# Score and output-projection PSUM banks in the attention tail, and vector-engine order in the first feed-forward slots

A Trainium2 kernel in raw Bass, reviewed for correctness before it was run.

## The reference

~~~python
import numpy as np
import jax
import jax.numpy as jnp
def _softmax(x, axis=-1):
    return jax.nn.softmax(x, axis=axis)
def _gelu(x):
    return jax.nn.gelu(x, approximate=True)
def _silu(x):
    return jax.nn.silu(x)
def _sigmoid(x):
    return jax.nn.sigmoid(x)
def _layernorm(x, axis=-1, eps=1e-05):
    m = jnp.mean(x, axis=axis, keepdims=True)
    v = jnp.var(x, axis=axis, keepdims=True)
    return (x - m) / jnp.sqrt(v + eps)
def _scatter_add(tgt, idx, src, axis=0):
    return tgt.at[idx].add(src)
def _segment_sum(src, seg, n):
    return jax.ops.segment_sum(src, seg, n)
kernel_name = 'mk_seq_postln_d1_jaxref_r8_c7cab3'
def setup_inputs(seed: int=0):
    np.random.seed(seed)
    _w = jnp.asarray
    def _L0_attn_setup():
        import jax, jax.numpy as jnp
        import numpy as np
        B, S, D = (2, 256, 512)
        NH, NKV = (32, 8)
        HD = D // NH
        N_REP = NH // NKV
        key = jax.random.key(seed)
        ks = jax.random.split(key, 5)
        scale = 0.02
        return {'x': jax.random.normal(ks[0], (B, S, D), dtype=jnp.float32), 'wq': jax.random.normal(ks[1], (D, NH * HD), dtype=jnp.float32) * scale, 'wk': jax.random.normal(ks[2], (D, NKV * HD), dtype=jnp.float32) * scale, 'wv': jax.random.normal(ks[3], (D, NKV * HD), dtype=jnp.float32) * scale, 'wo': jax.random.normal(ks[4], (NH * HD, D), dtype=jnp.float32) * scale}
    _L0_attn_in = _L0_attn_setup()
    def _L0_ffn_setup():
        import jax, jax.numpy as jnp
        import numpy as np
        DIM = 512
        INTER = 1792
        SPARSITY = 32
        RANK = 16
        key = jax.random.key(seed)
        ks = jax.random.split(key, 5)
        B, T = (32, 1)
        x = jax.random.normal(ks[0], (B, T, DIM), dtype=jnp.float32)
        c1_w = jax.random.normal(ks[1], (RANK, DIM), dtype=jnp.float32) * (1.0 / np.sqrt(DIM))
        c2_w = jax.random.normal(ks[2], (INTER, RANK), dtype=jnp.float32) * (1.0 / np.sqrt(RANK))
        w1 = jax.random.normal(ks[3], (INTER, DIM), dtype=jnp.float32) * (1.0 / np.sqrt(DIM))
        w2t = jax.random.normal(ks[4], (INTER, DIM), dtype=jnp.float32) * (1.0 / np.sqrt(INTER))
        return {'x': x, 'c1_w': c1_w, 'c2_w': c2_w, 'w1': w1, 'w2t': w2t}
    _L0_ffn_in = _L0_ffn_setup()
    _d = {'L0_attn_x': _L0_attn_in['x'], 'L0_attn_wq': _L0_attn_in['wq'], 'L0_attn_wk': _L0_attn_in['wk'], 'L0_attn_wv': _L0_attn_in['wv'], 'L0_attn_wo': _L0_attn_in['wo'], 'L0_ffn_c1_w': _L0_ffn_in['c1_w'], 'L0_ffn_c2_w': _L0_ffn_in['c2_w'], 'L0_ffn_w1': _L0_ffn_in['w1'], 'L0_ffn_w2t': _L0_ffn_in['w2t']}
    _x0 = _d['L0_attn_x']
    _d['L0_attn_x'] = jax.random.normal(jax.random.fold_in(jax.random.key(seed), 1), (4, 512, 512), dtype=_x0.dtype)
    del _x0
    return _d
def reference(L0_attn_x, L0_attn_wq, L0_attn_wk, L0_attn_wv, L0_attn_wo, L0_ffn_c1_w, L0_ffn_c2_w, L0_ffn_w1, L0_ffn_w2t):
    def _L0_attn_ref(x, wq, wk, wv, wo):
        import jax, jax.numpy as jnp
        import numpy as np
        B, S, D = (2, 256, 512)
        NH, NKV = (32, 8)
        HD = D // NH
        N_REP = NH // NKV
        bsz, toks, _ = x.shape
        q = (x @ wq).reshape(bsz, toks, NH, HD)
        k = (x @ wk).reshape(bsz, toks, NKV, HD)
        v = (x @ wv).reshape(bsz, toks, NKV, HD)
        qg = q.reshape(bsz, toks, NKV, N_REP, HD)
        scores = jnp.einsum('bqgrd,bkgd->bgrqk', qg, k) / jnp.sqrt(jnp.asarray(HD, x.dtype))
        attn = jax.nn.softmax(scores.astype(jnp.float32), axis=-1).astype(x.dtype)
        out = jnp.einsum('bgrqk,bkgd->bqgrd', attn, v)
        out = out.reshape(bsz, toks, NH * HD)
        return out @ wo
    def _L0_ffn_ref(x, c1_w, c2_w, w1, w2t):
        import jax, jax.numpy as jnp
        import numpy as np
        DIM = 512
        INTER = 1792
        SPARSITY = 32
        RANK = 16
        B, T, M = x.shape
        xf = x.reshape(B * T, M)
        inter = xf @ c1_w.T @ c2_w.T
        n_blocks = INTER // SPARSITY
        blk = inter.reshape(B * T, n_blocks, SPARSITY)
        idx = jnp.argmax(blk, axis=-1) + jnp.arange(0, INTER, SPARSITY)
        w1_g = w1[idx]
        w2_g = w2t[idx]
        h = jax.nn.relu(jnp.einsum('bkm,bm->bk', w1_g, xf))
        out = jnp.einsum('bk,bkm->bm', h, w2_g)
        return out.reshape(B, T, M)
    x = L0_attn_x
    x = _layernorm(x + _L0_attn_ref(x, L0_attn_wq, L0_attn_wk, L0_attn_wv, L0_attn_wo), axis=-1)
    x = _layernorm(x + _L0_ffn_ref(x, L0_ffn_c1_w, L0_ffn_c2_w, L0_ffn_w1, L0_ffn_w2t), axis=-1)
    return x
_drawn_inputs = setup_inputs
def setup_inputs(seed=0):
    import zlib
    import numpy as np
    out = dict(_drawn_inputs(seed))
    spreads = {}
    factors = {'L0_attn_wq': 6.906, 'L0_attn_wk': 6.764, 'L0_attn_wv': 3.314, 'L0_attn_wo': 3.225}
    for name, (base, spread) in spreads.items():
        noise = np.random.default_rng([zlib.crc32(name.encode()), seed]).standard_normal(out[name].shape)
        drawn = base * np.exp(spread * noise) if base else spread * noise
        out[name] = jnp.asarray(drawn.astype(out[name].dtype))
    for name, factor in factors.items():
        out[name] = (out[name] * factor).astype(out[name].dtype)
    return out
~~~

## The kernel before

This version passed the check below.

Parts that the change does not touch are left out, as marked.

~~~python
import concourse.bass as bass
from concourse import mybir
from contextlib import ExitStack
F32 = mybir.dt.float32
F32R = mybir.dt.float32r
BF16 = mybir.dt.bfloat16
ALU = mybir.AluOpType
ACT = mybir.ActivationFunctionType
AX = mybir.AxisListType
P = 128
NB = 4
S = 512
D = 512
NH, NKV = 32, 8
HD = D // NH
REP = NH // NKV
KT = D // P
TT = S // P
KV = NKV * HD
INTER, BLK, RANK = 1792, 32, 16
MT = INTER // P
CH = 448
NC = INTER // CH
EPS = 1e-5
BIG = 3.4028234e38
DMA = 16
STACK = 3 * HD
SHIFT = STACK
ROWS = STACK + 2
VW = 2 * HD
VG = NKV // 2
SUMS = P * S
NU = NB * NKV
WQ = D + 2 * KV
PARTS = 2 * P * (REP + 1) * S
def _scratch(nc, name, n):
    return nc.dram_tensor(name, (n,), F32, kind="Internal").ap()
def _overlays(nc):
    with ExitStack() as ctx:
        sb = lambda name, shape, dt=F32: ctx.enter_context(nc.sbuf_tensor(name, shape, dt))
# ... lines 41 to 46 left out
def _attend(nc, x, xT, w_qkv, wo, c1, c2, w1, dram, overlays, keep, late, passed):
    sums, operands, maxima, rden = dram
    w1_h, w1_l, c1_h, c1_l, c2_s, ident, xt_h, xt_l, u, wo_h, wo_l = keep
    w_raw, w_h, w_l, x_raw, x1, v_rows, parts = overlays
    att_parts2, y0, ps_max = late
    stats, wo_done, added, stat_done, y0_in, stage_out = passed
    att_h, att_l = zip((xt_h[1], xt_l[1]), (xt_h[0], xt_l[0]), att_parts2)
    QR = 5
    AHEAD = 3
    TASKS = REP + 2
    VTASK = TASKS - 1
    LAST = NB * TASKS
    TILES = 16
    NT = NU * TILES
    RING = (AHEAD + 1) * TILES
    LOADS = 8
    PRE = 2 * REP + 5
    FIRST_MAXIMA = 2 * TASKS - 1
    with ExitStack() as ctx:
        sb = lambda name, shape, dt=F32: ctx.enter_context(nc.sbuf_tensor(name, shape, dt))
        sem = lambda name: ctx.enter_context(nc.semaphore(name))
        sems = lambda name, n: [sem(f"{name}{j}") for j in range(n)]
        ps = lambda name, shape: ctx.enter_context(nc.psum_tensor(name, shape, F32))
        v = [sb(f"v{b}", [P, TT, NKV, VW]) for b in range(NB - 1)]
        w1_raw = [sb(f"w1_raw{j}", [P, CH]) for j in range(2)]
        den = sb("den", [P, P])
        v += [sb("v3", [P, TT, NKV, VW])]
        q = [sb(f"q{j}", [P, 2, S], F32R) for j in range(QR)]
        k_ = [sb(f"k{j}", [P, S], F32R) for j in range(QR)]
        neg_max = sb("neg_max", [P, RING])
        max_parts = sb("max_parts", [P, 2, 2, 2, TT], F32R)
        max_rows = [sb(f"max_rows{j}", [P, 32]) for j in range(2)]
        inv_den = sb("inv_den", [P, P])
        with ExitStack() as early:
            x0 = [early.enter_context(nc.sbuf_tensor(f"x_{part}0", [P, KT, S], F32R)) for part in "hl"]
        probs = [sb(f"probs{j}", [P, REP, S]) for j in range(2)]
        stage = [sb(f"stage{j}", [P, S]) for j in range(2)]
        with ExitStack() as late:
            att, inv = [late.enter_context(nc.sbuf_tensor(name, [P, REP, S], F32)) for name in ("att", "inv")]
# ... lines 86 to 92 left out
        projected, high_out, low_out = sem("projected"), sem("high_out"), sem("low_out")
        constants, v_copied, v_turned, v_ready = sem("constants"), sem("v_copied"), sem("v_turned"), sem("v_ready")
        ones_set, v_ones = sem("ones_set"), sem("v_ones")
        pre_in, pre_zero, pre = sem("pre_in"), sem("pre_zero"), sem("pre")
        part_out, unit_in, shift_in = sems("part_out", 2), sems("unit_in", QR), sems("shift_in", QR)
        max_mm, max_red = sem("max_mm"), sem("max_red")
        max_high, max_split, max_turned, max_out = sem("max_high"), sem("max_split"), sem("max_turned"), sems("max_out", 2)
        st_mm, exp_done, pv_done, stage_ready = sem("st_mm"), sem("exp_done"), sem("pv_done"), sem("stage_ready")
        den_in, inverted = sem("den_in"), sem("inverted")
        rden_out, att_in, inv_in = sem("rden_out"), sems("att_in", REP), sems("inv_in", REP)
        att_scaled, att_high, att_split = sem("att_scaled"), sem("att_high"), sem("att_split")
        w1_in, w1_high, w1_low = sems("w1_in", 2), sem("w1_high"), sem("w1_low")
        block = ctx.enter_context(nc.Block())
        def columns(o):
            at = D if o == 0 else (o - 1) * P if o < VTASK else D + KV
            return slice(at, at + P)
        def bank(i):
            return (*ps_st, ps_pv)[i % 4]
        def part(b, o):
            return (REP + 1) * b + o
        def task_taken(eng, i):
            b, o = divmod(i, TASKS)
            if o == VTASK:
                eng.wait_ge(v_ready, b + 1)
            else:
                eng.wait_ge(low_out, part(b, o) + 1)
        def pairs_at(b, o):
            task, pairs = TASKS * b + o - FIRST_MAXIMA, AHEAD * TILES // 2
            twos = pairs - (LAST - FIRST_MAXIMA)
            if task < twos:
                return range(max(2 * task, 0), max(2 * task + 2, 0))
            return range(task + twos, task + twos + 1)
        @block.sync
        def _(sp):
# ... lines 127 to 130 left out
            def load_unit(n):
                j, b, g = n % QR, n // NKV, n % NKV
                if n >= QR:
                    sp.wait_ge(st_mm, TILES * (n - QR + 1))
                elif n == 0:
                    sp.wait_ge(ones_set, 2 * QR)
                if g == 0:
                    sp.wait_ge(part_out[b % 2], (REP + 1) * DMA * (b // 2 + 1))
# ... lines 139 to 174 left out
            def load_reciprocals(b, r):
# ... lines 176 to 179 left out
                src = rden[at:at + NH * S].rearrange("(g r o t) -> r g o t", g=NKV, r=REP, o=1)
                sp.dma_start(inv[:, r], src[r].broadcast_to([NKV, HD, S])).then_inc(inv_in[r], DMA)
            w_v = w_qkv.rearrange("(k p) n -> p k n", p=P)
            for o in range(TASKS):
# ... lines 184 to 196 left out
            for n in range(NU):
# ... lines 198 to 210 left out
                if n == NU - 3:
                    sp.wait_ge(st_mm, TILES * (NU - 3))
                    sp.dma_start(y0[:], x[0:S * D].rearrange("(t p d) -> p t d", t=TT, p=P)).then_inc(y0_in, DMA)
            store_unit(NU - 1)
            sp.wait_ge(rden_out, DMA * (NB - 1))
        @block.gpsimd
        def _(pool):
            nc.gpsimd.memset(ident[:], 0.0).then_inc(constants, 1)
            pool.wait_ge(constants, 1)
            nc.gpsimd.affine_select(out=ident[:], in_=ident[:], compare_op=ALU.not_equal, fill=1.0, base=0,
                                    pattern=[[-1, P]], channel_multiplier=1).then_inc(constants, 1)
            for b in range(NB):
                nc.gpsimd.memset(v[b][:, :, :, HD:VW], 1.0).then_inc(v_ones, 1)
# ... lines 224 to 233 left out
            def load_shift(n):
                pool.wait_ge(max_out[n % 2], DMA * (n // 2 + 1))
                src = shift(n).rearrange("(a h w) -> a h w", a=2, h=2)
                if n >= QR:
                    pool.wait_ge(st_mm, TILES * (n - QR + 1))
                for a in range(2):
                    pool.dma_start(q[n % QR][64 * a + SHIFT:64 * a + SHIFT + 2].rearrange("p j t -> p (j t)").bitcast(F32),
                                   src[a]).then_inc(shift_in[n % QR], DMA)
            def load_raw():
                pool.wait_ge(projected, LAST)
# ... lines 244 to 261 left out
            def low_raw():
                pool.wait_ge(pre, REP + 2)
                for r in range(REP):
                    nc.gpsimd.tensor_tensor(wo_l[:, r], wo_raw[:, r], wo_h[:, r].bitcast(F32),
                                            ALU.subtract).then_inc(pre, 1)
                nc.gpsimd.tensor_tensor(c1_h[:, :, 3 * RANK:4 * RANK], c1_raw[:], c1_h[:, :, :RANK].bitcast(F32),
                                        ALU.subtract).then_inc(pre, 1)
            def split_c2():
                nc.gpsimd.tensor_copy(c2_s[:], c2_raw[:]).then_inc(pre, 1)
                pool.wait_ge(pre, PRE - 1)
                nc.gpsimd.tensor_tensor(c2_s[:RANK], c2_raw[:RANK], c2_s[:RANK].bitcast(F32),
                                        ALU.subtract).then_inc(pre, 1)
                pool.wait_ge(pre, PRE)
            w1_v = w1.rearrange("(k p) n -> p k n", p=P)
# ... lines 276 to 280 left out
            def split_w1(i):
# ... lines 282 to 289 left out
                nc.gpsimd.tensor_tensor(w1_l[:, k, c * CH:(c + 1) * CH], w1_raw[i % 2][:],
                                        w1_h[:, k, c * CH:(c + 1) * CH].bitcast(F32),
                                        ALU.subtract).then_inc(w1_low, 1)
            def scale(b, r):
                pool.wait_ge(att_in[r], DMA * (b + 1))
# ... lines 295 to 302 left out
            def high_max(n):
                at = n % (AHEAD + 1) * TILES
                src = neg_max[:, at:at + TILES].rearrange("p (t j a) -> p a j t", t=TT, j=2)
                pool.wait_ge(max_red, TILES // 2 * (n + 1))
                if n:
                    pool.wait_ge(max_turned, n)
                nc.gpsimd.tensor_copy(max_parts[:, :, 0], src).then_inc(max_high, 1)
            def low_max(n):
# ... lines 311 to 313 left out
                nc.gpsimd.tensor_tensor(max_parts[:, :, 1], src, max_parts[:, :, 0].bitcast(F32),
                                        ALU.subtract).then_inc(max_split, 1)
            for b in range(NB):
                for o in range(REP + 1):
# ... lines 318 to 356 left out
        def _(act):
# ... lines 358 to 396 left out
                    take_task(b, o)
                    if b + 1 < NB and 1 <= o <= KT:
                        high_x(b + 1, o - 1)
            for n in range(NU):
                for kt in range(TT):
                    for r in range(REP):
                        i = (n * TT + kt) * REP + r
                        if r == 3 and kt == 0 and n:
                            take_sums(n - 1)
                        act.wait_ge(st_mm, i + 1)
                        if r == 0 and n * TT + kt >= 2:
                            act.wait_ge(pv_done, n * TT + kt - 1)
                        nc.scalar.activation(probs[kt % 2][:, r], ps_st[i % 3][:], ACT.Exp,
                                             scale=float(HD) ** -0.5).then_inc(exp_done, 1)
            take_sums(NU - 1)
        @block.vector
        def _(dve):
            def low_w(o):
                dve.wait_ge(w_high, o + 1)
                nc.vector.tensor_tensor(w_l[:, :, columns(o)], w_raw[:, :, columns(o)],
                                        w_h[:, :, columns(o)].bitcast(F32), ALU.subtract).then_inc(w_split, 1)
            def low_x(b, k):
                dve.wait_ge(x_high, KT * b + k + 1)
                nc.vector.tensor_tensor(x_l[b][:, k], x_raw[:, k], x_h[b][:, k].bitcast(F32),
                                        ALU.subtract).then_inc(x_low, 1)
            def low_task(b, o):
                i, m = TASKS * b + o, part(b, o)
# ... lines 424 to 426 left out
                nc.vector.tensor_tensor(parts[b % 2][:, o, 1], bank(i)[:], parts[b % 2][:, o, 0].bitcast(F32),
                                        ALU.subtract).then_inc(low_out, 1)
            def take_v(b):
                dve.wait_ge(v_turned, b + 1)
# ... lines 431 to 433 left out
            def row_max(pair):
                dve.wait_ge(max_mm, 2 * (pair + 1))
                at = 2 * pair % RING
                nc.vector.tensor_reduce(neg_max[:, at:at + 2], ps_max[pair % 2][:], AX.X, ALU.max,
                                        negate=True).then_inc(max_red, 1)
            def turn_max(n):
                dve.wait_ge(max_split, n + 1)
                if n >= 2:
                    dve.wait_ge(max_out[n % 2], DMA * (n // 2))
                nc.vector.transpose(max_rows[n % 2][:], max_parts[:].rearrange("p a h j t -> p (a h j t)").bitcast(F32)
                                    ).then_inc(max_turned, 1)
            def invert(b):
                dve.wait_ge(den_in, DMA * (b + 1))
                if b:
                    dve.wait_ge(rden_out, DMA * b)
                nc.vector.reciprocal(inv_den[:], den[:]).then_inc(inverted, 1)
            def add_residual(t):
                dve.wait_ge(wo_done, t + 1)
                nc.vector.tensor_tensor(y0[:, t], ps_max[t // 2][:, t % 2], y0[:, t], ALU.add).then_inc(added, 1)
                dve.wait_ge(added, t + 1)
                nc.vector.bn_stats(stats[:, t], y0[:, t]).then_inc(stat_done, 1)
            low_w(0)
            for k in range(KT):
                low_x(0, k)
            for o in range(1, 4):
                low_w(o)
            low_task(0, 0)
            low_w(4)
            low_task(0, 1)
            low_w(5)
            for j in range(QR):
                for a in range(2):
                    nc.vector.memset(k_[j][64 * a + 32:64 * a + 64].bitcast(F32), 1.0).then_inc(ones_set, 1)
            for o in range(2, VTASK):
                low_task(0, o)
# ... lines 469 to 501 left out
        def _(pe):
            def project(b, o):
# ... lines 504 to 508 left out
                for k in range(KT):
                    if o == 0:
                        pe.wait_ge(x_low, KT * b + k + 1)
                    for n in range(3):
                        last = nc.tensor.matmul(bank(i)[:], (w_h, w_l, w_h)[n][:, k, columns(o)],
                                                (x_h, x_h, x_l)[n][b][:, k], start=(k == 0 and n == 0),
                                                stop=(k == KT - 1 and n == 2))
                last.then_inc(projected, 1)
            def turn_v(b):
                pe.wait_ge(v_copied, b + 1)
                if b == 0:
                    pe.wait_ge(constants, 2)
                for t in range(TT):
                    last = nc.tensor.transpose(bank(TASKS * b + VTASK)[:, t * P:(t + 1) * P],
                                               v_rows[:, t * P:(t + 1) * P], ident[:])
                last.then_inc(v_turned, 1)
            def scores(tile):
                if tile >= NT:
                    return
                n, i = divmod(tile, TILES)
                t, j, a = i // 4, i // 2 % 2, i % 2
                if i == 0:
                    pe.wait_ge(unit_in[n % QR], LOADS * DMA * (n // QR + 1))
                if a == 0 and tile >= 4:
                    pe.wait_ge(max_red, tile // 2 - 1)
                nc.tensor.matmul(ps_max[tile // 2 % 2][:, a], q[n % QR][64 * a:64 * a + STACK, j, t * P:(t + 1) * P],
                                 k_[n % QR][64 * a:64 * a + STACK, :], start=True, stop=True).then_inc(max_mm, 1)
            def scores_t(n, kt, r):
                i = (n * TT + kt) * REP + r
                if kt == 0 and r == 0:
                    pe.wait_ge(shift_in[n % QR], 2 * DMA * (n // QR + 1))
                if i < 3:
                    task_taken(pe, max(j for j in range(LAST) if j % 4 == i))
                else:
                    pe.wait_ge(exp_done, i - 2)
                a, j = r % 2, r // 2
                nc.tensor.matmul(ps_st[i % 3][:], k_[n % QR][64 * a:64 * a + ROWS, kt * P:(kt + 1) * P],
                                 q[n % QR][64 * a:64 * a + ROWS, j, :], start=True, stop=True).then_inc(st_mm, 1)
            def weigh(n, kt):
                b, g = divmod(n, NKV)
                pe.wait_ge(exp_done, (n * TT + kt + 1) * REP)
                if kt == 0 and n:
                    pe.wait_ge(stage_ready, n)
                elif kt == 0:
                    task_taken(pe, LAST - 1)
                    pe.wait_ge(v_ready, NB)
                    pe.wait_ge(v_ones, NB)
                for r in range(REP):
                    last = nc.tensor.matmul(ps_pv[32 * r:32 * r + VW], v[b][:, kt, g], probs[kt % 2][:, r],
                                            start=(kt == 0), stop=(kt == TT - 1))
                last.then_inc(pv_done, 1)
            def project_out(part_):
                t, third = divmod(part_, 3)
                if part_ == 0:
                    pe.wait_ge(max_red, NT // 2)
                    pe.wait_ge(pre, PRE)
                    pe.wait_ge(att_split, REP)
                for i in range(4 * third, 4 * third + 4):
                    r, (a, w) = i // 3, ((att_h, wo_h), (att_h, wo_l), (att_l, wo_h))[i % 3]
                    last = nc.tensor.matmul(ps_max[t // 2][:, t % 2], a[0][:, r, t * P:(t + 1) * P], w[:, r],
                                            start=(i == 0), stop=(i == 11))
                if third == 2:
                    last.then_inc(wo_done, 1)
            for o in range(TASKS):
                project(0, o)
            for b in range(1, NB):
                for o in range(TASKS):
                    project(b, o)
                    if o == 0:
                        turn_v(b - 1)
                    for pair in pairs_at(b, o):
                        scores(2 * pair)
                        scores(2 * pair + 1)
            turn_v(NB - 1)
            for n in range(NU):
                for kt in range(TT):
                    step = n * TT + kt
                    ahead = 4 * step + AHEAD * TILES
                    scores_t(n, kt, 0)
                    scores_t(n, kt, 1)
                    scores(ahead)
                    scores(ahead + 1)
                    scores_t(n, kt, 2)
                    if step:
                        weigh(*divmod(step - 1, TT))
                    scores_t(n, kt, 3)
                    scores(ahead + 2)
                    scores(ahead + 3)
                    if n >= NU - AHEAD:
                        project_out(step - TT * (NU - AHEAD))
            weigh(NU - 1, TT - 1)
def _feed_forward(nc, x, x1, out, w2, w2_late, sums, rden, keep, late, passed):
    w1_h, w1_l, c1_h, c1_l, c2_s, ident, xt_h, xt_l, u, wo_h, wo_l = keep
    U = TT
    W2_OWN = MT - REP
    marks = lambda m: TT + 1 + m
    late_rows = lambda t: TT + 1 + MT + t
    att_parts2, y0, pairs = late
    stats, wo_done, added, stat_done, y0_in, stage_out = passed
    att_h, att_l = zip((xt_h[1], xt_l[1]), (xt_h[0], xt_l[0]), att_parts2, (xt_h[1], xt_l[1]))
    with ExitStack() as ctx:
        sb = lambda name, shape, dt=F32: ctx.enter_context(nc.sbuf_tensor(name, shape, dt))
        sem = lambda name: ctx.enter_context(nc.semaphore(name))
        ps = lambda name, shape, dt=F32: ctx.enter_context(nc.psum_tensor(name, shape, dt))
        with ExitStack() as under:
            w2_raw = under.enter_context(nc.sbuf_tensor("w2_raw", [P, W2_OWN, D], F32))
# ... lines 615 to 618 left out
        with ExitStack() as under:
            att = under.enter_context(nc.sbuf_tensor("att3", [P, REP, D], F32))
        w2_h = sb("w2_h", [P, W2_OWN, D], F32R)
        den, inv_den = sb("den_last", [P, P]), sb("inv_den_last", [P, P])
        with ExitStack() as under:
            inv = under.enter_context(nc.sbuf_tensor("inv3", [P, REP, D], F32))
# ... lines 625 to 668 left out
        FRONT = [*range(TT), U, marks(0), marks(1)]
        ORDER = [(0, s) for s in FRONT]
        ORDER += [step for b in range(NB) for m in range(MT) for step in slot_steps(b, m)]
        def w2_tile(own, late, m):
            return own[:, W2_OWN - 1 - m] if m < W2_OWN else late[:, m - W2_OWN]
        def number(b, s):
            return ORDER.index((b, s))
        def prep_bank(b, s):
            return ps_prep[number(b, s) % 2]
        @block.sync
        def _(sp):
            def load_x(b, t):
                i = (b - 1) * TT + t
                if i >= 2:
                    bb, tt = divmod(i - 2, TT)
                    sp.wait_ge(prep_mm, number(bb + 1, tt) + 1)
                sp.wait_ge(x1_out[b], DMA)
                sp.wait_ge(att_scaled, REP)
                sp.dma_start(x_sb[t % 2][:], x1[(b * TT + t) * P * D:(b * TT + t + 1) * P * D].rearrange(
                    "(p d) -> p d", p=P)).then_inc(x_in[t % 2], DMA)
            def load_w2(m):
                if m >= 2:
                    sp.wait_ge(wo_done, TT * (NB - 1))
                if m >= W2_OWN:
                    sp.wait_ge(prep_mm, number(0, late_rows(TT - 1)) + 1)
                sp.dma_start(w2_tile(w2_raw, w2_late, m), w2[m * P:(m + 1) * P]).then_inc(w2_in[m], DMA)
            def load_att():
# ... lines 696 to 714 left out
            for j in range(2):
                sp.wait_ge(stage_out[j], NU // 2 * DMA)
            sp.dma_start(den[:], last.rearrange("(n h d q t) -> n h d q t", n=NH, h=2, d=HD, t=P)[:, 1, 0]
                         ).then_inc(den_in, DMA)
# ... lines 719 to 752 left out
        def _(pool):
            nc.gpsimd.memset(neg_half[:], -0.5).then_inc(constants, 1)
            def low_w2(m):
                pool.wait_ge(w2_high, m + 1)
                nc.gpsimd.tensor_tensor(w2_tile(w2_l, wo_l, m), w2_tile(w2_raw, w2_late, m),
                                        w2_tile(w2_h, wo_h, m).bitcast(F32), ALU.subtract).then_inc(w2_low, 1)
            def low_g(b, m):
                i = b * MT + m
# ... lines 761 to 763 left out
                nc.gpsimd.tensor_tensor(g_l[m % 2][:], picked[m % 2][:], g_h[m % 2][:].bitcast(F32),
                                        ALU.subtract).then_inc(g_ready, 1)
            def root(round_):
                pool.wait_ge(var_ready, round_ + 1)
# ... lines 768 to 783 left out
            def mark(i):
                pool.wait_ge(reached_ready, i + 1)
                pool.wait_ge(mask_t_ready, i)
                nc.gpsimd.tensor_tensor(marked[:], reached[:, :, 1:], reached[:, :, :BLK], ALU.subtract
                                        ).then_inc(marks_ready, 1)
            pool.wait_ge(constants, 1)
            root(0)
            for j in range(2):
                pool.wait_ge(stage_out[j], NU // 2 * DMA)
            nc.gpsimd.memset(gate[:], BIG).then_inc(constants, 1)
            nc.gpsimd.memset(reached[:, :, 0:1], 0.0).then_inc(constants, 1)
            pool.wait_ge(constants, 3)
            nc.gpsimd.memset(gate[:, :, 0:1], -BIG).then_inc(constants, 1)
            root(1)
            low_w2(0)
# ... lines 799 to 880 left out
        def _(dve):
            def step(b, s):
                n, bank = number(b, s), prep_bank(b, s)
                dve.wait_ge(prep_mm, n + 1)
                if s < TT:
# ... lines 886 to 893 left out
                    dve.wait_ge(prep_half, (TT + 1) * b + s + 1)
                    nc.vector.tensor_tensor(dst[1], src, dst[0].bitcast(F32), ALU.subtract).then_inc(prep_done, 1)
                elif s > marks(MT - 1):
                    t = s - late_rows(0)
                    dve.wait_ge(y_in[0], DMA)
                    nc.vector.tensor_tensor(y[0][:, t], bank[:], y[0][:, t], ALU.add).then_inc(prep_done, 1)
                    dve.wait_ge(prep_done, n + 1)
                    nc.vector.bn_stats(stats[:, t], y[0][:, t]).then_inc(stat_done, 1)
                elif s == U:
                    dst = us[b % 2]
                    if b == 0:
                        nc.vector.tensor_copy(dst[:], bank[0:80]).then_inc(prep_half, 1)
                    dve.wait_ge(prep_half, (TT + 1) * (b + 1))
                    low = slice(2 * RANK, 3 * RANK)
                    nc.vector.tensor_tensor(dst[low], bank[low], dst[low].bitcast(F32), ALU.subtract
                                            ).then_inc(prep_done, 1)
                else:
                    i = b * MT + s - TT - 1
                    if i:
                        dve.wait_ge(reached_ready, i)
                    nc.vector.transpose(ps_turned[:].rearrange("p n k -> p (n k)"), bank[:]).then_inc(prep_done, 1)
                    dve.wait_ge(prep_done, n + 1)
                    if i == 0:
                        dve.wait_ge(constants, 4)
                    nc.vector.tensor_tensor_scan(
                        ps_turned[:].rearrange("p n k -> p (n k)"), gate[:].rearrange("p n k -> p (n k)"),
                        ps_turned[:].rearrange("p n k -> p (n k)"), 0.0, ALU.min, ALU.max).then_inc(scanned, 1)
                    dve.wait_ge(scanned, i + 1)
                    nc.vector.tensor_copy(top[:], ps_turned[:, :, BLK - 1]).then_inc(topped, 1)
                    dve.wait_ge(topped, i + 1)
                    if i:
                        dve.wait_ge(marks_ready, i)
                    nc.vector.tensor_tensor(
                        reached[:, :, 1:], ps_turned[:],
                        top[:].rearrange("p (n o) -> p n o", o=1).broadcast_to([P, S // BLK, BLK]),
                        ALU.is_equal).then_inc(reached_ready, 1)
                    if i < MT:
                        dve.wait_ge(reached_ready, i + 1)
                        if i:
                            dve.wait_ge(mask_t_ready, i)
                        nc.vector.tensor_tensor(marked[:], reached[:, :, 1:], reached[:, :, :BLK], ALU.subtract
                                                ).then_inc(marks_ready, 1)
            def turn_marks(i):
                dve.wait_ge(marks_ready, i + 1)
                if i >= 2:
                    dve.wait_ge(picked_ready, i - 1)
                nc.vector.transpose(mask_t[i % 2][:], marked[:].rearrange("p n k -> p (n k)")).then_inc(mask_t_ready, 1)
            def pick(b, m):
                i = b * MT + m
                dve.wait_ge(h_done, i + 1)
                dve.wait_ge(mask_t_ready, i + 1)
                if i >= 2:
                    dve.wait_ge(g_ready, i - 1)
                nc.vector.scalar_tensor_tensor(picked[m % 2][:], ps_h[:], 0.0, mask_t[m % 2][:], ALU.max,
                                               ALU.mult).then_inc(picked_ready, 1)
            def add_rows(b, t):
                dve.wait_ge(y_in[b % 3], DMA)
                dve.wait_ge(wo_done, TT * b + t + 1)
                nc.vector.tensor_tensor(y[b % 3][:, t], ps_out[t][:], y[b % 3][:, t], ALU.add).then_inc(added, 1)
            def row_statistics(b, t):
                dve.wait_ge(added, TT * b + t + 1)
                nc.vector.bn_stats(stats[:, t], y[b % 3][:, t]).then_inc(stat_done, 1)
            def add_residual(b, t):
                add_rows(b, t)
                row_statistics(b, t)
            def add(b):
                dve.wait_ge(y_in[0], DMA * (2 + b))
                dve.wait_ge(out_mm, MT * (b + 1))
                for t in range(TT):
                    nc.vector.tensor_tensor(y[0][:, t], ps_out[t][:], y[0][:, t], ALU.add).then_inc(y_ready, 1)
            def statistics(b, tiles):
                for t in tiles:
                    dve.wait_ge(y_ready, TT * b + t + 1)
                    nc.vector.bn_stats(stats[:, t], y[0][:, t]).then_inc(stat_done, 1)
            def variance(round_):
# ... lines 969 to 973 left out
                dve.wait_ge(aggr_done, TT * (round_ + 1))
                nc.vector.tensor_scalar(var[:], mv[:, :, 1], EPS, None, ALU.add).then_inc(var_ready, 1)
            def front(s):
                step(0, s)
            variance(0)
            dve.wait_ge(den_in, DMA)
            nc.vector.reciprocal(inv_den[:], den[:]).then_inc(inverted, 1)
            for t in range(TT):
                add_residual(1, t)
            for t in range(TT):
                front(t)
            variance(1)
            add_residual(2, 0)
            add_residual(2, 1)
            front(U)
            front(marks(0))
            turn_marks(0)
            pick(0, 0)
            add_rows(2, 2)
            front(marks(1))
            turn_marks(1)
            pick(0, 1)
            add_rows(2, 3)
            row_statistics(2, 2)
            row_statistics(2, 3)
            for b in range(NB):
                for m in range(MT):
                    i, steps = b * MT + m, slot_steps(b, m)
                    for following in steps:
                        if not U < following[1] <= marks(MT - 1):
                            step(*following)
                    if i >= 2:
                        pick(b, m)
                    if 2 <= i + 1 < NB * MT:
                        turn_marks(i + 1)
                    if i + 2 < NB * MT:
                        step(*steps[-1])
                    if b and m == 0:
                        add(b - 1)
                    if b and m == 1:
                        statistics(b - 1, (0, 1))
                    if b and m == 2:
                        statistics(b - 1, (2, 3))
                        variance(NB + b - 1)
                    if (b, m) == (0, 2):
                        variance(2)
                    if (b, m) == (0, 8):
                        variance(NB - 1)
            dve.wait_ge(y_in[0], DMA * (NB + 1))
            for t in range(TT):
                dve.wait_ge(last_mm, t + 1)
                nc.vector.tensor_tensor(y[0][:, t], ps_out[t][:], y[0][:, t], ALU.add).then_inc(y_ready, 1)
                dve.wait_ge(y_ready, TT * (NB - 1) + t + 1)
                nc.vector.bn_stats(stats[:, t], y[0][:, t]).then_inc(stat_done, 1)
            variance(2 * NB - 1)
        @block.tensor
        def _(pe):
            def step(b, s):
                n, bank = number(b, s), prep_bank(b, s)
                if n >= 2:
                    pe.wait_ge(prep_done, n - 1)
                if s < TT:
                    if b:
# ... lines 1037 to 1042 left out
                elif s == U:
                    pe.wait_ge(prep_done, n)
                    for k in range(KT):
                        for c, xx in ((c1_h, xt_h), (c1_l, xt_l)):
# ... lines 1047 to 1056 left out
                else:
                    m = s - TT - 1
                    pe.wait_ge(prep_done, number(b, U) + 1)
                    last = nc.tensor.matmul(bank[:], c2_s[:, m * P:(m + 1) * P], us[b % 2][:], start=True, stop=True)
                last.then_inc(prep_mm, 1)
            def front(s):
                step(0, s)
            def project_out(b, t):
                pe.wait_ge(added, TT * (b - 1) + t + 1)
                for r in range(REP):
                    for i, (a, w) in enumerate(((att_h, wo_h), (att_h, wo_l), (att_l, wo_h))):
                        last = nc.tensor.matmul(ps_out[t][:], a[b][:, r, t * P:(t + 1) * P], w[:, r],
                                                start=(r == 0 and i == 0), stop=(r == REP - 1 and i == 2))
                last.then_inc(wo_done, 1)
            def inner_up(b, m, ks):
                i = b * MT + m
                if ks[0] == 0:
                    if i:
                        pe.wait_ge(picked_ready, i)
                    if m == 0:
                        pe.wait_ge(prep_done, number(b, TT - 1) + 1)
                for k in ks:
                    for n, (w, xx) in enumerate(((w1_h, xt_h), (w1_h, xt_l), (w1_l, xt_h))):
                        last = nc.tensor.matmul(ps_h[:], w[:, k, m * P:(m + 1) * P], xx[b % 2][:, k],
                                                start=(k == 0 and n == 0), stop=(k == KT - 1 and n == 2))
                if ks[-1] == KT - 1:
                    last.then_inc(h_done, 1)
            def inner_down(b, m, ts):
                i = b * MT + m
# ... lines 1086 to 1089 left out
                for t in ts:
                    if m == 0 and b:
                        pe.wait_ge(y_ready, TT * (b - 1) + t + 1)
                    elif m == 0:
                        pe.wait_ge(added, TT * (NB - 2) + t + 1)
                    for n, (g, w) in enumerate(((g_h, (w2_h, wo_h)), (g_h, (w2_l, wo_l)), (g_l, (w2_h, wo_h)))):
                        last = nc.tensor.matmul(ps_out[t][:], g[m % 2][:, t * P:(t + 1) * P], w2_tile(*w, m),
                                                start=(m == 0 and n == 0), stop=(m == MT - 1 and n == 2))
                    if i == NB * MT - 1:
                        last.then_inc(last_mm, 1)
                if ts[-1] == TT - 1 and i < NB * MT - 1:
                    last.then_inc(out_mm, 1)
            for t in range(TT):
                project_out(1, t)
# ... lines 1104 to 1132 left out
def build(nc, x, xT, w_qkv, wo, c1, c2, w1, w2, out):
# ... lines 1134 to 1136 left out
    with ExitStack() as ctx:
        sb = lambda name, shape, dt=F32: ctx.enter_context(nc.sbuf_tensor(name, shape, dt))
# ... lines 1139 to 1143 left out
        with ExitStack() as under:
            w2_late = under.enter_context(nc.sbuf_tensor("w2_late", [P, REP, D], F32))
# ... lines 1146 to 1152 left out
        with ExitStack() as under:
            att_parts2 = [under.enter_context(nc.sbuf_tensor(f"att_{part}2", [P, REP, S], F32R)) for part in "hl"]
            under.enter_context(nc.sbuf_tensor("under_y0", [P, 3 * 2 * S], F32))
            y0 = under.enter_context(nc.sbuf_tensor("yf0", [P, TT, D], F32))
        late = att_parts2, y0, [ctx.enter_context(nc.psum_tensor(f"ps_pair{j}", [P, 2, S], F32)) for j in range(2)]
        sem = lambda name: ctx.enter_context(nc.semaphore(name))
# ... lines 1159 to 1161 left out
def kernel(L0_attn_x, L0_attn_wq, L0_attn_wk, L0_attn_wv, L0_attn_wo, L0_ffn_c1_w, L0_ffn_c2_w, L0_ffn_w1,
# ... lines 1163 to 1177 left out
    args = [nc.dram_tensor(name, a.shape, mybir.dt.from_np(a.dtype), kind="ExternalInput").ap()
            for name, a in arrays.items()]
    out = nc.dram_tensor("out", (NB * S * D,), F32, kind="ExternalOutput").ap()
# ... lines 1181 to 1184 left out
~~~

## The change

For the last three attention units the row-maximum banks are no longer all needed. The change therefore gives the transposed scores a ring of five PSUM banks instead of three and issues the fourth score matmul before the previous step's weighting. The first batch's output projection is confined to the other pair of banks, with a wait on the residual add before each bank is used again. In the feed-forward block, the block-argmax chain is split from the transpose that feeds it. In the early slots the vector engine can then run picks and residual adds sooner, while the order of preparation steps stays the same.

~~~diff
--- before.py
+++ after.py
@@ -61,8 +61,9 @@
     RING = (AHEAD + 1) * TILES
     LOADS = 8
     PRE = 2 * REP + 5
     FIRST_MAXIMA = 2 * TASKS - 1
+    WIDE = (NU - AHEAD) * TILES
     with ExitStack() as ctx:
         sb = lambda name, shape, dt=F32: ctx.enter_context(nc.sbuf_tensor(name, shape, dt))
         sem = lambda name: ctx.enter_context(nc.semaphore(name))
         sems = lambda name, n: [sem(f"{name}{j}") for j in range(n)]
@@ -107,8 +108,13 @@
             at = D if o == 0 else (o - 1) * P if o < VTASK else D + KV
             return slice(at, at + P)
         def bank(i):
             return (*ps_st, ps_pv)[i % 4]
+        def score_bank(i):
+            if i < WIDE:
+                return ps_st[i % 3]
+            return (ps_st[WIDE % 3], ps_st[(WIDE + 1) % 3], ps_max[1][:, 0], ps_max[1][:, 1], ps_st[(WIDE + 2) % 3]
+                    )[(i - WIDE) % 5]
         def part(b, o):
             return (REP + 1) * b + o
         def task_taken(eng, i):
             b, o = divmod(i, TASKS)
@@ -405,9 +411,9 @@
                             take_sums(n - 1)
                         act.wait_ge(st_mm, i + 1)
                         if r == 0 and n * TT + kt >= 2:
                             act.wait_ge(pv_done, n * TT + kt - 1)
-                        nc.scalar.activation(probs[kt % 2][:, r], ps_st[i % 3][:], ACT.Exp,
+                        nc.scalar.activation(probs[kt % 2][:, r], score_bank(i)[:], ACT.Exp,
                                              scale=float(HD) ** -0.5).then_inc(exp_done, 1)
             take_sums(NU - 1)
         @block.vector
         def _(dve):
@@ -448,9 +454,9 @@
                     dve.wait_ge(rden_out, DMA * b)
                 nc.vector.reciprocal(inv_den[:], den[:]).then_inc(inverted, 1)
             def add_residual(t):
                 dve.wait_ge(wo_done, t + 1)
-                nc.vector.tensor_tensor(y0[:, t], ps_max[t // 2][:, t % 2], y0[:, t], ALU.add).then_inc(added, 1)
+                nc.vector.tensor_tensor(y0[:, t], ps_max[0][:, t % 2], y0[:, t], ALU.add).then_inc(added, 1)
                 dve.wait_ge(added, t + 1)
                 nc.vector.bn_stats(stats[:, t], y0[:, t]).then_inc(stat_done, 1)
             low_w(0)
             for k in range(KT):
@@ -538,12 +544,16 @@
                 if kt == 0 and r == 0:
                     pe.wait_ge(shift_in[n % QR], 2 * DMA * (n // QR + 1))
                 if i < 3:
                     task_taken(pe, max(j for j in range(LAST) if j % 4 == i))
+                elif i < WIDE + 2:
+                    pe.wait_ge(exp_done, i - 2)
+                elif i < WIDE + 4:
+                    pe.wait_ge(max_red, NT // 2)
                 else:
-                    pe.wait_ge(exp_done, i - 2)
+                    pe.wait_ge(exp_done, i - 4)
                 a, j = r % 2, r // 2
-                nc.tensor.matmul(ps_st[i % 3][:], k_[n % QR][64 * a:64 * a + ROWS, kt * P:(kt + 1) * P],
+                nc.tensor.matmul(score_bank(i)[:], k_[n % QR][64 * a:64 * a + ROWS, kt * P:(kt + 1) * P],
                                  q[n % QR][64 * a:64 * a + ROWS, j, :], start=True, stop=True).then_inc(st_mm, 1)
             def weigh(n, kt):
                 b, g = divmod(n, NKV)
                 pe.wait_ge(exp_done, (n * TT + kt + 1) * REP)
@@ -562,11 +572,13 @@
                 if part_ == 0:
                     pe.wait_ge(max_red, NT // 2)
                     pe.wait_ge(pre, PRE)
                     pe.wait_ge(att_split, REP)
+                if t >= 2 and third == 0:
+                    pe.wait_ge(added, t - 1)
                 for i in range(4 * third, 4 * third + 4):
                     r, (a, w) = i // 3, ((att_h, wo_h), (att_h, wo_l), (att_l, wo_h))[i % 3]
-                    last = nc.tensor.matmul(ps_max[t // 2][:, t % 2], a[0][:, r, t * P:(t + 1) * P], w[:, r],
+                    last = nc.tensor.matmul(ps_max[0][:, t % 2], a[0][:, r, t * P:(t + 1) * P], w[:, r],
                                             start=(i == 0), stop=(i == 11))
                 if third == 2:
                     last.then_inc(wo_done, 1)
             for o in range(TASKS):
@@ -588,11 +600,14 @@
                     scores_t(n, kt, 1)
                     scores(ahead)
                     scores(ahead + 1)
                     scores_t(n, kt, 2)
+                    if n >= NU - AHEAD:
+                        scores_t(n, kt, 3)
                     if step:
                         weigh(*divmod(step - 1, TT))
-                    scores_t(n, kt, 3)
+                    if n < NU - AHEAD:
+                        scores_t(n, kt, 3)
                     scores(ahead + 2)
                     scores(ahead + 3)
                     if n >= NU - AHEAD:
                         project_out(step - TT * (NU - AHEAD))
@@ -911,29 +926,31 @@
                     i = b * MT + s - TT - 1
                     if i:
                         dve.wait_ge(reached_ready, i)
                     nc.vector.transpose(ps_turned[:].rearrange("p n k -> p (n k)"), bank[:]).then_inc(prep_done, 1)
-                    dve.wait_ge(prep_done, n + 1)
-                    if i == 0:
-                        dve.wait_ge(constants, 4)
-                    nc.vector.tensor_tensor_scan(
-                        ps_turned[:].rearrange("p n k -> p (n k)"), gate[:].rearrange("p n k -> p (n k)"),
-                        ps_turned[:].rearrange("p n k -> p (n k)"), 0.0, ALU.min, ALU.max).then_inc(scanned, 1)
-                    dve.wait_ge(scanned, i + 1)
-                    nc.vector.tensor_copy(top[:], ps_turned[:, :, BLK - 1]).then_inc(topped, 1)
-                    dve.wait_ge(topped, i + 1)
+            def first_in_block(i):
+                b, m = divmod(i, MT)
+                dve.wait_ge(prep_done, number(b, marks(m)) + 1)
+                if i == 0:
+                    dve.wait_ge(constants, 4)
+                nc.vector.tensor_tensor_scan(
+                    ps_turned[:].rearrange("p n k -> p (n k)"), gate[:].rearrange("p n k -> p (n k)"),
+                    ps_turned[:].rearrange("p n k -> p (n k)"), 0.0, ALU.min, ALU.max).then_inc(scanned, 1)
+                dve.wait_ge(scanned, i + 1)
+                nc.vector.tensor_copy(top[:], ps_turned[:, :, BLK - 1]).then_inc(topped, 1)
+                dve.wait_ge(topped, i + 1)
+                if i:
+                    dve.wait_ge(marks_ready, i)
+                nc.vector.tensor_tensor(
+                    reached[:, :, 1:], ps_turned[:],
+                    top[:].rearrange("p (n o) -> p n o", o=1).broadcast_to([P, S // BLK, BLK]),
+                    ALU.is_equal).then_inc(reached_ready, 1)
+                if i < MT:
+                    dve.wait_ge(reached_ready, i + 1)
                     if i:
-                        dve.wait_ge(marks_ready, i)
-                    nc.vector.tensor_tensor(
-                        reached[:, :, 1:], ps_turned[:],
-                        top[:].rearrange("p (n o) -> p n o", o=1).broadcast_to([P, S // BLK, BLK]),
-                        ALU.is_equal).then_inc(reached_ready, 1)
-                    if i < MT:
-                        dve.wait_ge(reached_ready, i + 1)
-                        if i:
-                            dve.wait_ge(mask_t_ready, i)
-                        nc.vector.tensor_tensor(marked[:], reached[:, :, 1:], reached[:, :, :BLK], ALU.subtract
-                                                ).then_inc(marks_ready, 1)
+                        dve.wait_ge(mask_t_ready, i)
+                    nc.vector.tensor_tensor(marked[:], reached[:, :, 1:], reached[:, :, :BLK], ALU.subtract
+                                            ).then_inc(marks_ready, 1)
             def turn_marks(i):
                 dve.wait_ge(marks_ready, i + 1)
                 if i >= 2:
                     dve.wait_ge(picked_ready, i - 1)
@@ -986,29 +1003,38 @@
             add_residual(2, 0)
             add_residual(2, 1)
             front(U)
             front(marks(0))
+            first_in_block(0)
             turn_marks(0)
             pick(0, 0)
             add_rows(2, 2)
             front(marks(1))
+            first_in_block(1)
+            add_rows(2, 3)
             turn_marks(1)
             pick(0, 1)
-            add_rows(2, 3)
             row_statistics(2, 2)
             row_statistics(2, 3)
             for b in range(NB):
                 for m in range(MT):
                     i, steps = b * MT + m, slot_steps(b, m)
+                    if i == 4:
+                        step(0, marks(i + 1))
                     for following in steps:
                         if not U < following[1] <= marks(MT - 1):
                             step(*following)
                     if i >= 2:
                         pick(b, m)
+                    if 1 <= i <= 3:
+                        step(0, marks(i + 1))
+                    if 1 <= i <= 4:
+                        first_in_block(i + 1)
                     if 2 <= i + 1 < NB * MT:
                         turn_marks(i + 1)
-                    if i + 2 < NB * MT:
+                    if 4 <= i < NB * MT - 2:
                         step(*steps[-1])
+                        first_in_block(i + 2)
                     if b and m == 0:
                         add(b - 1)
                     if b and m == 1:
                         statistics(b - 1, (0, 1))
~~~

## The check

The check is the build for the chip, then a run in the instruction-level simulator with its race detector on. The run must end, and the outputs must be finite and agree with the reference within bounds. The ways it can end:

A. it passes
B. a data race: two accesses to the same memory (SBUF, PSUM or DRAM) that nothing orders, a PSUM bank conflict among them
C. a semaphore race: a wait that different increments can meet, or an increment or clear that is not ordered with a wait and can change what the wait sees
D. deadlock or hang: instructions wait on each other for ever, whether the build finds the cycle, the simulator stops, or the run times out
E. NaN or inf turns up in an output or on the way
F. wrong values: finite, but they differ from the reference by more than the check allows
G. a read of memory that was never written or still holds another tile's data, or an access out of bounds
H. the build refuses the kernel: no space, an operand or instruction that the hardware rules do not allow, or a check of the builder such as low-precision accumulation
I. the chip stops the program with an error

## The review, before the run

**Score ring.** `WIDE` = 29·16 = 464, and 464 % 3 = 2. The five-ring is therefore st[2], st[0], max1[0], max1[1], st[1].
- i=464 reuses the bank of 461 and waits for `exp_done` ≥ 462. i=465 reuses 462 and waits for 463.
- i=466 and 467 take `ps_max[1]` after `max_red` ≥ 256. The last `scores` tile is 4·115+48+3 = 511, issued at step 115, so no maximum matmul comes later.
- i=468 takes st[1], last used by 463, and waits for 464. From 469 on, the previous user is i−5 and the wait `i - 4` covers it.

ACT reads through the same `score_bank(i)` after `st_mm` ≥ i+1. The two halves of `ps_max[1]` are separate 2 KiB banks, so no bank is shared.

**Fourth score before `weigh`.** `scores_t(n, kt, 3)` at step s waits for the exponential with index 4s−2. That one needs only `weigh(s-3)`, because ACT waits `pv_done` ≥ (s−1)−1. `take_sums(n-1)` at r=3, kt=0 needs `weigh(4n-1)`. PE issues that right after the four scores, which wait for nothing later than 4s−2. There is no cycle. `probs` stays guarded by `pv_done`.

**Projection on `ps_max[0]`.** Tile 2 reuses bank 0 after `added` ≥ 1 and tile 3 reuses bank 1 after `added` ≥ 2. These are new PE waits on DVE, first at step 122.
- `added` = 1 needs `wo_done` = 1 (step 118), `y0` (loaded after `st_mm` ≥ 464), and the DVE work in front.
- `turn_max(31)` already had to finish before PE step 124. The visible thresholds behind it are `st_mm` ≤ 432. A stored sum could matter only up to unit 29, which `weigh` finishes at step 120.

**Handover to the feed-forward block.** `project_out(1, 0)` waits only for `added` ≥ 1, yet `ps_out[0]`, apparently `pairs[0][:, 0]`, is now read last by `add_residual(2)`. The semaphore alone would not cover this. The same function reads `att_h[1]` with no wait on `att_split`, which is not passed on. The barrier at the end of the first Block covers both reads. Exponential 511 reads `ps_max[1][:, 0]`. The final `weigh` waits for `exp_done` ≥ 512 on PE, so that is ordered as well.

**Feed-forward coverage.** Marks 2, 3 and 4 run at i=1, 2, 3. Mark 5 opens i=4, and marks 6 to 55 run at the ends of i=4 to 53. `first_in_block` runs for 0, 1, then 2–5, then 6–55, each exactly once.

**Single buffers.**
- `ps_turned`: each transpose waits `reached_ready` ≥ i, and block i−1 always precedes it.
- `marked`: where `first_in_block(i)` writes it (i < `MT`), it waits `mask_t_ready` ≥ i from i=1 on, and `turn_marks(i-1)` always precedes it; from i=`MT` on GpSimd's `mark(i)` writes it behind the same wait.
- `top` and `reached` keep their waits.
- `mask_t`: turn i+1 follows pick i−1.

**Preparation order.** `ORDER` is unchanged, so DVE must still increment `prep_done` in its order. Delaying marks 2–4 is right only if slots 1–3 hold no other step. `slot_steps` is not shown, so this place deserves the least trust. An extra step there would let PE overwrite an unread bank. The evidence favours safety: mark 5 is placed before slot 4's other steps. Four late rows, four rows of the next batch and one U step fit slots 4–12 exactly. `variance(NB - 1)` at slot 8 agrees with late rows in 4–7.

**PE against DVE.** Marks 3 and 4 now follow picks 2 and 3. PE needs mark 3 done for mark 5 in slot 3, while pick 2 needs `inner_up(0, 2)`, apparently issued in slot 2. Mark 6 needs mark 5, which is done before pick 4. `add_rows(2, 3)` before `pick(0, 1)` needs `wo_done` = 12. That projection waits for `added` ≥ 8 and not for the second pick.

**Numerics and shapes.** The arithmetic is the same. `ps_max[1][:, 0]` is [P, S], as `ps_st` is.

Chances: A 86%, B 5%, C 1%, D 5%, E 0.5%, F 1.5%, G 0.5%, H 0.5%, I 0%.
Forecast: A.

## The result

The version passed the check. It also gave the right result on a Trainium2 chip.

## An earlier try

An earlier version of this change deadlocked:

~~~text
DeadlockException: Deadlock detected!
simulate(): machine quiescent with 41 timeline(s) still parked — deadlock:
  core 0 I-6197: parked on SemWait { wait: SyncWait { sync_type: semaphore, id: 175, ant_name: Some("prep_mm"), wait_mode: sem_ge_imm, wait_value: Some(18), wait_reg: None }, receive_overhead_ns: 0 }
  core 0 I-6337: parked on SemWait { wait: SyncWait { sync_type: semaphore, id: 185, ant_name: Some("g_high"), wait_mode: sem_ge_imm, wait_value: Some(5), wait_reg: None }, receive_overhead_ns: 8 }
  core 0 I-6721: parked on SemWait { wait: SyncWait { sync_type: semaphore, id: 184, ant_name: Some("picked_ready"), wait_mode: sem_ge_imm, wait_value: Some(5), wait_reg: None }, receive_overhead_ns: 4 }
  core 0 I-7146: parked on SemWait { wait: SyncWait { sync_type: semaphore, id: 177, ant_name: Some("prep_done"), wait_mode: sem_ge_imm, wait_value: Some(12), wait_reg: None }, receive_overhead_ns: 7 }
  core 0 I-7149: parked on DeviceAcquire { device: Engine { engine: DVE, component: WAIT_STAGE }, role: OTHER, parts: DeviceParts { mask: 65535, mode: 0 } }
[cut]
~~~

From that version to this one:

~~~diff
--- before.py
+++ after.py
@@ -921,39 +921,41 @@
                     dve.wait_ge(prep_half, (TT + 1) * (b + 1))
                     low = slice(2 * RANK, 3 * RANK)
                     nc.vector.tensor_tensor(dst[low], bank[low], dst[low].bitcast(F32), ALU.subtract
                                             ).then_inc(prep_done, 1)
                 else:
                     i = b * MT + s - TT - 1
                     if i:
                         dve.wait_ge(reached_ready, i)
                     nc.vector.transpose(ps_turned[:].rearrange("p n k -> p (n k)"), bank[:]).then_inc(prep_done, 1)
-                    dve.wait_ge(prep_done, n + 1)
-                    if i == 0:
-                        dve.wait_ge(constants, 4)
-                    nc.vector.tensor_tensor_scan(
-                        ps_turned[:].rearrange("p n k -> p (n k)"), gate[:].rearrange("p n k -> p (n k)"),
-                        ps_turned[:].rearrange("p n k -> p (n k)"), 0.0, ALU.min, ALU.max).then_inc(scanned, 1)
-                    dve.wait_ge(scanned, i + 1)
-                    nc.vector.tensor_copy(top[:], ps_turned[:, :, BLK - 1]).then_inc(topped, 1)
-                    dve.wait_ge(topped, i + 1)
+            def first_in_block(i):
+                b, m = divmod(i, MT)
+                dve.wait_ge(prep_done, number(b, marks(m)) + 1)
+                if i == 0:
+                    dve.wait_ge(constants, 4)
+                nc.vector.tensor_tensor_scan(
+                    ps_turned[:].rearrange("p n k -> p (n k)"), gate[:].rearrange("p n k -> p (n k)"),
+                    ps_turned[:].rearrange("p n k -> p (n k)"), 0.0, ALU.min, ALU.max).then_inc(scanned, 1)
+                dve.wait_ge(scanned, i + 1)
+                nc.vector.tensor_copy(top[:], ps_turned[:, :, BLK - 1]).then_inc(topped, 1)
+                dve.wait_ge(topped, i + 1)
+                if i:
+                    dve.wait_ge(marks_ready, i)
+                nc.vector.tensor_tensor(
+                    reached[:, :, 1:], ps_turned[:],
+                    top[:].rearrange("p (n o) -> p n o", o=1).broadcast_to([P, S // BLK, BLK]),
+                    ALU.is_equal).then_inc(reached_ready, 1)
+                if i < MT:
+                    dve.wait_ge(reached_ready, i + 1)
                     if i:
-                        dve.wait_ge(marks_ready, i)
-                    nc.vector.tensor_tensor(
-                        reached[:, :, 1:], ps_turned[:],
-                        top[:].rearrange("p (n o) -> p n o", o=1).broadcast_to([P, S // BLK, BLK]),
-                        ALU.is_equal).then_inc(reached_ready, 1)
-                    if i < MT:
-                        dve.wait_ge(reached_ready, i + 1)
-                        if i:
-                            dve.wait_ge(mask_t_ready, i)
-                        nc.vector.tensor_tensor(marked[:], reached[:, :, 1:], reached[:, :, :BLK], ALU.subtract
-                                                ).then_inc(marks_ready, 1)
+                        dve.wait_ge(mask_t_ready, i)
+                    nc.vector.tensor_tensor(marked[:], reached[:, :, 1:], reached[:, :, :BLK], ALU.subtract
+                                            ).then_inc(marks_ready, 1)
             def turn_marks(i):
                 dve.wait_ge(marks_ready, i + 1)
                 if i >= 2:
                     dve.wait_ge(picked_ready, i - 1)
                 nc.vector.transpose(mask_t[i % 2][:], marked[:].rearrange("p n k -> p (n k)")).then_inc(mask_t_ready, 1)
             def pick(b, m):
                 i = b * MT + m
                 dve.wait_ge(h_done, i + 1)
                 dve.wait_ge(mask_t_ready, i + 1)
@@ -996,41 +998,48 @@
             for t in range(TT):
                 add_residual(1, t)
             for t in range(TT):
                 front(t)
             variance(1)
             add_residual(2, 0)
             add_residual(2, 1)
             front(U)
             front(marks(0))
+            first_in_block(0)
             turn_marks(0)
             pick(0, 0)
             add_rows(2, 2)
             front(marks(1))
+            first_in_block(1)
             add_rows(2, 3)
             turn_marks(1)
             pick(0, 1)
             row_statistics(2, 2)
             row_statistics(2, 3)
             for b in range(NB):
                 for m in range(MT):
                     i, steps = b * MT + m, slot_steps(b, m)
+                    if i == 4:
+                        step(0, marks(i + 1))
                     for following in steps:
                         if not U < following[1] <= marks(MT - 1):
                             step(*following)
                     if i >= 2:
                         pick(b, m)
+                    if 1 <= i <= 3:
+                        step(0, marks(i + 1))
                     if 1 <= i <= 4:
-                        step(0, marks(i + 1))
+                        first_in_block(i + 1)
                     if 2 <= i + 1 < NB * MT:
                         turn_marks(i + 1)
                     if 4 <= i < NB * MT - 2:
                         step(*steps[-1])
+                        first_in_block(i + 2)
                     if b and m == 0:
                         add(b - 1)
                     if b and m == 1:
                         statistics(b - 1, (0, 1))
                     if b and m == 2:
                         statistics(b - 1, (2, 3))
                         variance(NB + b - 1)
                     if (b, m) == (0, 2):
                         variance(2)
~~~

## Which parts matter

Each of these was run through the same check:

- the change without its part at lines 409 to 452 (from `nc.scalar.activation(probs[kt % 2][:, r], ps_st[i % 3][:], ACT.Exp,`) of the kernel before: failed with a data race ("PsumBankConflict: PSUM bank conflict (core 0): Activation READ(ps_st1) and the earlier PE WRITE(ps_st1) both use PSUM bank 5, partitions 0-31, and nothing orders them: the earlier instruction is PE instruction #1753 and engine Activation is only synchronized with PE instructions through #1743. Two engines may not access one 2048-byte PSUM bank within the same 32-partition quadrant at the same time, reads included and whether or not their bytes overlap (here partitions 0-127 on PE and 0-127 on Activation): the bank is one single-ported RAM per partition a")
- the change without its part at lines 542 to 568 (from `else:`) of the kernel before: failed with a data race ("PsumBankConflict: PSUM bank conflict (core 0): Activation READ(ps_pair1) and the earlier DVE READ(ps_pair1) both use PSUM bank 2, partitions 0-31, and nothing orders them: the earlier instruction is DVE instruction #346 and engine Activation is only synchronized with DVE instructions through #344. Two engines may not access one 2048-byte PSUM bank within the same 32-partition quadrant at the same time, reads included and whether or not their bytes overlap (here partitions 0-127 on DVE and 0-127 on Activation): the bank is one single-ported RAM per partit")

## Why

**Preparation order, decided by the earlier try.** PE fills the preparation banks in `ORDER`, and DVE must raise `prep_done` in the same order. `FRONT` holds seven steps, numbers 0 to 6.

With marks 2 to 5 alone in the next four slots, mark 5 is number 10 and slot 4's late row is number 11. The print fits this. The `prep_mm` wait of 18 is what `load_w2` computes from `number(0, late_rows(TT - 1)) + 1` if that row is number 17, and rows at 11, 13, 15 and 17 give it. `slot_steps` itself is not printed, so this is inferred.

In the earlier try, slot 4 ran the late row, then `pick(b, m)`, then `step(0, marks(i + 1))` for mark 5. The late row adds, raises `prep_done`, and then executes `dve.wait_ge(prep_done, n + 1)`, which is 12. Numbers 0 to 9 and the row itself give 11. The missing increment is mark 5's transpose, which comes later in the same DVE queue.

So DVE waited for itself. I-7146 is parked on 12; taking it as DVE's is an inference from I-7149, three later, which is parked at DVE's wait stage. The waits on `picked_ready` ≥ 5 and `g_high` ≥ 5 fit pick 4 standing behind that row.

The version that passed puts `if i == 4: step(0, marks(i + 1))` before the slot's other steps. `first_in_block(5)` then runs after the pick. Its `ps_turned` is free, because the transpose waits for `reached_ready` ≥ 5 and `first_in_block(4)` ran in slot 3.

**Writer and reader of the score ring.** `WIDE` is 464. Old and new formulas agree at 464 and 465 and first differ at 466, where `i % 3` gives `ps_st[1]` and `score_bank` gives `ps_max[1][:, 0]`.

The run that kept the old ACT read, and with it the old `add_residual` read, failed on `ps_st1`. Matmul 468 writes that bank after only `exp_done` ≥ 464, while ACT's read 466 is ordered only after matmul 466. After matmul 466, PE issues one score, four `weigh` matmuls, four projection matmuls and then 468. That makes ten, as from #1743 to #1753, if waits take no numbers.

With both sides on `score_bank`, index i−5 is the previous user from 469 on, and `pe.wait_ge(exp_done, i - 4)` covers it. Index 468 follows 463, which the same wait also covers. A wait of `i - 5` would be one exponential short (not run).

**Entry into `ps_max[1]`.** The last `scores` pair begins at tile 510 and waits only for `max_red` ≥ 254. Row maxima 254 and 255 are therefore still unordered with PE, and 255 reads `ps_max[1]`.

`pe.wait_ge(max_red, NT // 2)` at 466 and 467 closes this, and ACT inherits the order through `st_mm`. The run without the PE-side part, which holds this wait along with the new write banks and the projection's change, failed on `ps_pair1`, ACT's read against DVE's read. The two-instruction gap from #344 to #346 fits maxima 253 and 255.

**Projection on `ps_max[0]`.** Tiles 2 and 3 reuse the banks of tiles 0 and 1. `pe.wait_ge(added, t - 1)` asks for the first and second add, at steps 122 and 125. The pass shows that DVE reaches those adds in time. Leaving out this wait alone was not run.

**Fourth score before `weigh`.** From step 117 on it waits for exponential 4s−2, which needs no weighting later than `weigh(s-3)`. At step 116 it waits for `max_red` ≥ 256 instead, whose last score pair PE issued at step 115. The pass shows that no cycle arises.

**Not settled.** Whether splitting the mark chain was needed, apart from moving mark 5, was not run.

## On a chip

The chip run gave the right result, but one run does not cover every timing of the engines. The Trainium skill's PSUM page ("PSUM — Partial Sum Buffer") says that colliding reads can return wrong data near the edge of the overlap even when no error is raised, so bank order has to rest on the waits rather than on a clean run. Whether the change made the kernel faster rests on nothing shown.

## The review in hindsight

The forecast was right. Two steps decided it. The first was working the five-bank ring through index by index, including the `max_red` ≥ 256 entry at 466 and 467. Both runs with a part left out failed in that area. The second was matching the placement of mark 5 against `ORDER`.

The review named the preparation order as the place deserving least trust, and the earlier try did fail there.

One gap in the review matters. It wrote that "An extra step there would let PE overwrite an unread bank." That names only one consequence of a misplaced step. In the late-row branch, `dve.wait_ge(prep_done, n + 1)` follows the row's own increment. A row run ahead of a pending mark therefore stops DVE on a count that only its own later instruction can supply. That branch is printed. Counting `FRONT` plus marks 2 to 5, on the review's own reading of the unprinted `slot_steps`, would have shown why mark 5 had to come before slot 4's late row. A smaller slip: the wait on exponential 4s−2 holds from step 117 on, since index 467 at step 116 waits for `max_red`, as the review's own ring section says.

## What to carry to other kernels

When steps that raise a shared counting semaphore are reordered on one engine, check every wait on that semaphore, in the same engine's queue and in the queues of other engines that take the count as leave to reuse a buffer. A step that waits for its own number plus one can hang if an earlier-numbered step was moved behind it, and another engine can overwrite the buffer that the moved step has not read. When a PSUM bank ring changes, change writer, reader and reuse wait together. At the switch, count which old reader of each newly borrowed bank the existing waits still leave uncovered, reads against reads included.
